# A change to a kernel

A Trainium2 kernel in raw Bass. Each change is traced through the code before it is run; then its result is given, and at the end why.

## The reference

~~~python
import numpy as np
import jax
import jax.numpy as jnp
def _softmax(x, axis=-1):
    return jax.nn.softmax(x, axis=axis)
def _gelu(x):
    return jax.nn.gelu(x, approximate=True)
def _silu(x):
    return jax.nn.silu(x)
def _sigmoid(x):
    return jax.nn.sigmoid(x)
def _layernorm(x, axis=-1, eps=1e-05):
    m = jnp.mean(x, axis=axis, keepdims=True)
    v = jnp.var(x, axis=axis, keepdims=True)
    return (x - m) / jnp.sqrt(v + eps)
def _scatter_add(tgt, idx, src, axis=0):
    return tgt.at[idx].add(src)
def _segment_sum(src, seg, n):
    return jax.ops.segment_sum(src, seg, n)
kernel_name = 'mk_decoder_postln_d1_seqx_r4_70ca60'
def setup_inputs(seed: int=0):
    np.random.seed(seed)
    _w = jnp.asarray
    def _rec_inputs():
        import jax
        import jax.numpy as jnp
        _rk = jax.random.key(seed)
        x = 7.22e-05 + 1 * jax.random.normal(jax.random.fold_in(_rk, 1), (64, 256, 256), jnp.float32)
        _lenS = 256 - jax.random.randint(jax.random.fold_in(_rk, 7), (64,), 0, max(1, 256 // 4) + 1, jnp.int32)
        _lenS2 = 77 - jax.random.randint(jax.random.fold_in(_rk, 8), (64,), 0, max(1, 77 // 4) + 1, jnp.int32)
        _ctx_1024P = jax.random.normal(jax.random.fold_in(_rk, 11), (64, 16, 256), jnp.float32)
        _ctx_1024c = jax.random.dirichlet(jax.random.fold_in(_rk, 511), 0.3 * jnp.ones((16,), jnp.float32), (64, 77))
        _ctx_1024t = jnp.einsum('bsk,bkd->bsd', _ctx_1024c, _ctx_1024P)
        _ctx_1024t = _ctx_1024t * jax.lax.rsqrt(jnp.mean(jnp.square(_ctx_1024t)) + 1e-12) * 0.953939
        ctx_1024 = 4.13588e-05 + 0.999923 * (_ctx_1024t + 0.3 * jax.random.normal(jax.random.fold_in(_rk, 611), (64, 77, 256), jnp.float32))
        return (x, ctx_1024)
    x, ctx_1024 = _rec_inputs()
    def _L0_attn_setup():
        import jax, jax.numpy as jnp
        import numpy as np
        N_HEAD = 16
        key = jax.random.key(seed)
        ks = jax.random.split(key, 9)
        B, S, E = (2, 512, 256)
        sd = 1.0 / np.sqrt(E)
        inp = {'x': jax.random.normal(ks[0], (B, S, E), dtype=jnp.float32), 'Wq': jax.random.normal(ks[1], (E, E), dtype=jnp.float32) * sd, 'bq': jnp.zeros((E,), dtype=jnp.float32), 'Wk': jax.random.normal(ks[2], (E, E), dtype=jnp.float32) * sd, 'bk': jnp.zeros((E,), dtype=jnp.float32), 'Wv': jax.random.normal(ks[3], (E, E), dtype=jnp.float32) * sd, 'bv': jnp.zeros((E,), dtype=jnp.float32), 'Wp': jax.random.normal(ks[4], (E, E), dtype=jnp.float32) * sd, 'bp': jnp.zeros((E,), dtype=jnp.float32)}
        return inp
    _L0_attn_all = _L0_attn_setup()
    _L0_attn_in = {k: v for k, v in _L0_attn_all.items() if k in ('Wq', 'bq', 'Wk', 'bk', 'Wv', 'bv', 'Wp', 'bp')}
    del _L0_attn_all
    def _L0_xattn_setup():
        import jax, jax.numpy as jnp
        import numpy as np
        NEG_INF = 1000000000.0
        key = jax.random.key(seed)
        kq, kv = jax.random.split(key)
        B, T, D = (4, 512, 256)
        query = jax.random.normal(kq, (B, T, D), dtype=jnp.float32)
        value = jax.random.normal(kv, (B, T, D), dtype=jnp.float32)
        return {'query': query, 'value': value}
    _L0_xattn_all = _L0_xattn_setup()
    _L0_xattn_in = {k: v for k, v in _L0_xattn_all.items() if k in ()}
    del _L0_xattn_all
    def _L0_ffn_setup():
        import jax, jax.numpy as jnp
        import numpy as np
        EPS = 1e-05
        @jax.custom_vjp
        def ste_quantize(w):
            scale = jnp.maximum(jnp.mean(jnp.abs(w)), EPS)
            return jnp.clip(jnp.round(w / scale), -1.0, 1.0)
        def _ste_fwd(w):
            return (ste_quantize(w), None)
        def _ste_bwd(_, g):
            return (g,)
        ste_quantize.defvjp(_ste_fwd, _ste_bwd)
        key = jax.random.key(seed)
        k1, k2 = jax.random.split(key)
        x = jax.random.normal(k1, (8, 2048, 256), dtype=jnp.float32)
        weight = jax.random.normal(k2, (256, 256), dtype=jnp.float32) * 0.02
        return {'x': x, 'weight': weight}
    _L0_ffn_all = _L0_ffn_setup()
    _L0_ffn_in = {k: v for k, v in _L0_ffn_all.items() if k in ('weight',)}
    del _L0_ffn_all
    return {'x': x, 'ctx_1024': ctx_1024, 'L0_attn_Wq': _L0_attn_in['Wq'], 'L0_attn_bq': _L0_attn_in['bq'], 'L0_attn_Wk': _L0_attn_in['Wk'], 'L0_attn_bk': _L0_attn_in['bk'], 'L0_attn_Wv': _L0_attn_in['Wv'], 'L0_attn_bv': _L0_attn_in['bv'], 'L0_attn_Wp': _L0_attn_in['Wp'], 'L0_attn_bp': _L0_attn_in['bp'], 'L0_ffn_weight': _L0_ffn_in['weight']}
def reference(x, ctx_1024, L0_attn_Wq, L0_attn_bq, L0_attn_Wk, L0_attn_bk, L0_attn_Wv, L0_attn_bv, L0_attn_Wp, L0_attn_bp, L0_ffn_weight):
    import jax
    import jax.numpy as jnp
    def _L0_attn_ref(x, Wq, bq, Wk, bk, Wv, bv, Wp, bp):
        import jax, jax.numpy as jnp
        import numpy as np
        N_HEAD = 16
        B, S, E = x.shape
        H = N_HEAD
        D = E // H
        def split(h):
            return h.reshape(B, S, H, D).transpose(0, 2, 1, 3)
        q = split(x @ Wq.T + bq)
        k = split(x @ Wk.T + bk)
        v = split(x @ Wv.T + bv)
        scale = 1.0 / jnp.sqrt(jnp.asarray(D, dtype=x.dtype))
        attn = jnp.einsum('bhsd,bhtd->bhst', q, k) * scale
        causal = jnp.tril(jnp.ones((S, S), dtype=bool))
        attn = jnp.where(causal[None, None], attn, jnp.asarray(-jnp.inf, dtype=attn.dtype))
        attn = jax.nn.softmax(attn, axis=-1)
        y = jnp.einsum('bhst,bhtd->bhsd', attn, v)
        y = y.transpose(0, 2, 1, 3).reshape(B, S, E)
        return y @ Wp.T + bp
    def _L0_xattn_ref(query, value):
        import jax, jax.numpy as jnp
        import numpy as np
        NEG_INF = 1000000000.0
        k = value
        scores = jnp.einsum('bqd,bkd->bqk', query, k)
        Tq, Tv = (scores.shape[-2], scores.shape[-1])
        causal_mask = jnp.tril(jnp.ones((Tq, Tv), dtype=bool))
        scores = scores - NEG_INF * (~causal_mask).astype(scores.dtype)
        weights = jax.nn.softmax(scores, axis=-1)
        result = jnp.einsum('bqv,bvd->bqd', weights, value)
        return result
    def _L0_ffn_ref(x, weight):
        import jax, jax.numpy as jnp
        import numpy as np
        EPS = 1e-05
        @jax.custom_vjp
        def ste_quantize(w):
            scale = jnp.maximum(jnp.mean(jnp.abs(w)), EPS)
            return jnp.clip(jnp.round(w / scale), -1.0, 1.0)
        def _ste_fwd(w):
            return (ste_quantize(w), None)
        def _ste_bwd(_, g):
            return (g,)
        ste_quantize.defvjp(_ste_fwd, _ste_bwd)
        w_ternary = ste_quantize(weight)
        scale = jnp.maximum(jnp.mean(jnp.abs(weight)), EPS)
        return jnp.einsum('bsi,oi->bso', x, w_ternary * scale)
    x = _layernorm(x + _L0_attn_ref(x, L0_attn_Wq, L0_attn_bq, L0_attn_Wk, L0_attn_bk, L0_attn_Wv, L0_attn_bv, L0_attn_Wp, L0_attn_bp), axis=-1)
    x = _layernorm(x + _L0_xattn_ref(x, ctx_1024), axis=-1)
    x = _layernorm(x + _L0_ffn_ref(x, L0_ffn_weight), axis=-1)
    return x
_drawn_inputs = setup_inputs
def setup_inputs(seed=0):
    import zlib
    import numpy as np
    out = dict(_drawn_inputs(seed))
    spreads = {'L0_attn_bq': (0.0, 0.1),
     'L0_attn_bk': (0.0, 0.1),
     'L0_attn_bv': (0.0, 0.1),
     'L0_attn_bp': (0.0, 0.1)}
    factors = {}
    for name, (base, spread) in spreads.items():
        noise = np.random.default_rng([zlib.crc32(name.encode()), seed]).standard_normal(out[name].shape)
        drawn = base * np.exp(spread * noise) if base else spread * noise
        out[name] = jnp.asarray(drawn.astype(out[name].dtype))
    for name, factor in factors.items():
        out[name] = (out[name] * factor).astype(out[name].dtype)
    return out
~~~

## The kernel

This version passes the check below. Parts that the changes do not touch are left out, as marked.

~~~python
from contextlib import ExitStack
import concourse.bass as bass
from concourse import mybir
F32 = mybir.dt.float32
F32R = mybir.dt.float32r
BF16 = mybir.dt.bfloat16
ALU = mybir.AluOpType
ACT = mybir.ActivationFunctionType
AX = mybir.AxisListType
P = 128
HEADS = 16
DH = 16
QUADS = 4
PB = 2
SLOTS = 24
HW = 32
NPARTS = 6
KROWS = NPARTS * DH
LEAD = 10
NEG = -1.0e30
EPS = 1e-5
def decoder_layer(nc, x, ctx_in, wq, bq, wk, bk, wv, bv, wp, bp, wf, out):
    B, S, E = x.shape
    C = ctx_in.shape[1]
    NP = B // PB
    T = S // P
    KT = PB * T
    EC = E // P
    TOK = PB * S
    CP = 80
    SCALE = float(DH) ** -0.5
# ... lines 32 to 35 left out
    with ExitStack() as ctx:
        def sb(name, shape, dt=F32):
            return ctx.enter_context(nc.sbuf_tensor(name, shape, dt))
        def bank(name):
            return ctx.enter_context(nc.psum_tensor(name, [P, 512], F32))
        class Signal:
            def __init__(self, name, per, step=1):
                self.sem = ctx.enter_context(nc.semaphore(name))
                self.per, self.step = per, step
            def value(self, pair, k):
                return pair * (self.per * self.step) + k * self.step
        def need(eng, signal, pair, k):
            v = signal.value(pair, k)
            if isinstance(v, int) and v <= 0:
                return
            eng.wait_ge(signal.sem, v)
        def need_apart(eng, signal, pair, k):
            v = signal.value(pair, k)
            if isinstance(v, int):
                return need(eng, signal, pair, k)
            v = eng.to_reg(v)
            eng.wait_ge(cst, CONSTANTS)
            eng.wait_ge(signal.sem, v)
        ps_av, ps_head = bank("ps_av"), bank("ps_head")
        ps_tail, ps_max, ps_st = ([bank(f"{n}{i}") for i in range(2)] for n in ("ps_tail", "ps_max", "ps_st"))
        ident = sb("ident", [P, P])
        ident_b = sb("ident_b", [P, P], BF16)
        causal_b = sb("causal_b", [P, 4, P], BF16)
        xmask = sb("xmask", [P, KT, C])
        neg_half = sb("neg_half", [P, KT])
        ones = sb("ones", [P, P])
        zeros = sb("zeros", [P, PB * T * 4])
        w_raw = sb("w_raw", [P, 5, EC, E])
        wT_hi = [sb(f"wT_hi{i}", [P, EC, E], F32R) for i in range(4)]
# ... lines 70 to 83 left out
        rest = sb("rest", [P, 2, TOK])
        stack = [sb(f"stack{i}", [P, HEADS, TOK], BF16) for i in range(2)]
        v_ext = sb("v_ext", [P, KT, HEADS, HW])
        rowmax = sb("rowmax", [P, 2, PB, T, 4])
        rowmax2 = sb("rowmax2", [P, 2, PB, 4])
        negmax = sb("negmax", [P, PB, T, 2, 4], BF16)
        negmax_t = sb("negmax_t", [8, TOK], BF16)
        probs = sb("probs", [P, 2, 6, 512])
        xres = sb("xres", [P, KT, E])
        ctx_sb = sb("ctx_sb", [C, PB, E])
        ctxT = sb("ctxT", [P, PB * EC, CP])
        y_sb = sb("y_sb", [P, QUADS, PB, S])
        rden = sb("rden", [P, KT, HEADS])
# ... lines 97 to 119 left out
        W_IN = 16 * 9
        w_in = Signal("w_in", 1, W_IN)
        x_in = Signal("x_in", 1, 16)
        xres_in = Signal("xres_in", 1, 16)
        ctx_landed = Signal("ctx_landed", 1, 16)
        stack_in = [[Signal(f"{n}_stack_in{q}", 4, 16) for n in "qk"] for q in range(QUADS)]
        mrow_in = [Signal(f"mrow_in{q}", 1, 16) for q in range(QUADS)]
        out_done = [Signal(f"out_done{b}", 1, 16) for b in range(PB)]
        mm_xT, mm_qk, mm_v = Signal("mm_xT", 2), Signal("mm_qk", 4), Signal("mm_v", 2)
        mm_mT, mm_ctxT = Signal("mm_mT", 4), Signal("mm_ctxT", 1)
        mm_max, mm_st, mm_av = Signal("mm_max", SLOTS), Signal("mm_st", SLOTS), Signal("mm_av", 8)
        mm_y, mm_ynT, mm_proj = Signal("mm_y", 4), Signal("mm_ynT", 2), Signal("mm_proj", 2)
        mm_h1T, mm_sc, mm_pT = Signal("mm_h1T", 2), Signal("mm_sc", 1), Signal("mm_pT", 1)
        mm_xav, mm_h2T, mm_ffn = Signal("mm_xav", 2), Signal("mm_h2T", 2), Signal("mm_ffn", 2)
        xT_hi_ok, qk_hi_ok, v_ok = Signal("xT_hi_ok", 2), Signal("qk_hi_ok", 4), Signal("v_ok", 2)
# ... lines 135 to 145 left out
        neghi_ok, negmax_ok = Signal("neghi_ok", 4), Signal("negmax_ok", 4)
        sel_ok, low_ok, xres_ok = Signal("sel_ok", SLOTS), Signal("low_ok", 4), Signal("xres_ok", 1)
        rstd_ok, shift_ok = Signal("rstd_ok", 3), Signal("shift_ok", 3)
        cst = ctx.enter_context(nc.semaphore("cst"))
        CONSTANTS = 10 + KT
        vcst = ctx.enter_context(nc.semaphore("vcst"))
        prep_mm = ctx.enter_context(nc.semaphore("prep_mm"))
        prep_hi = ctx.enter_context(nc.semaphore("prep_hi"))
        prep_lo = ctx.enter_context(nc.semaphore("prep_lo"))
        block = ctx.enter_context(nc.Block())
        def run(eng, iteration):
            iteration(-1, load=True, head=True)
            iteration(0, load=True, head=True, main=True)
            iteration(1, load=True, head=True, main=True, tail=True)
            iteration(2, load=True, head=True, main=True, tail=True, late=True)
            with eng.Fori(3, NP - 2) as p:
                iteration(p, load=True, head=True, main=True, tail=True, late=True)
            iteration(NP - 2, head=True, main=True, tail=True, late=True)
            iteration(NP - 1, main=True, tail=True, late=True)
            iteration(NP, tail=True, late=True)
            iteration(NP + 1, late=True)
        def max_unit(p, s, main, head):
            if s + LEAD < SLOTS:
                return (p, s + LEAD) if main else None
            return (p + 1, s + LEAD - SLOTS) if head else None
        MT_SLOT = {21: 0, 3: 1, 9: 2, 15: 3}
        STACK_SLOT = {0: ((3, 1),), 3: ((3, 0),), 9: ((0, 0),), 11: ((0, 1),),
                      14: ((1, 0),), 16: ((1, 1),), 19: ((2, 0),), 21: ((2, 1),)}
        X_SLOT, RES_SLOT, BIAS_SLOT = 4, 2, 3
        XT_SLOT, XT_HI_SLOT, XT_LO_SLOT = {3: 0, 4: 1}, {3.5: 0, 4: 1}, {3.5: 0, 4: 1}
        QK_SLOT = {5: (0, 0), 7.5: (0, 1), 14.5: (1, 0), 16: (1, 1)}
        QK_HI_SLOT = {5: (0, 0), 7.5: (0, 1), 14.5: (1, 0), 16: (1, 1)}
        QK_REST_SLOT = {5.5: (0, 0), 8: (0, 1), 14.5: (1, 0), 16.5: (1, 1)}
        QK_MID_SLOT = {6.5: (0, 0), 8.5: (0, 1), 16: (1, 0), 18.5: (1, 1)}
        QK_LOW_SLOT = {7: (0, 0), 10: (0, 1), 17: (1, 0), 20: (1, 1)}
        V_SLOT, V_READ_SLOT = {0: 0, 1.5: 1}, {0: 0, 2.5: 1}
        HEADS_SLOT, DIVIDE_SLOT = {6: (0, 1), 8: (2, 3)}, {6.5: (0, 1), 8.5: (2, 3)}
        YNT_SLOT, YNT_HI_SLOT, YNT_LO_SLOT = 10.5, 10.5, 10.5
        PROJ_SLOT, PROJ_READ_SLOT = {12: 0, 13: 1}, {12: 0, 13: 1}
        CTXT_SLOT, CTXT_READ_SLOT = 13, 13.5
        STATS_SLOT, POW_SLOT = {13.5: 0, 22: 1, 28.5: 2}, {14: 0, 24: 1, 29: 2}
        NORM_SLOT = {14: (0, 0), 15: (0, 1), 24.5: (1, 0), 25: (1, 1), 30.5: (2, 0), 36.5: (2, 1)}
        H1T_SLOT, H1T_READ_SLOT = 16.5, 16.5
        SCORE_SLOT, SCORE_MAX_SLOT, SOFTMAX_SLOT = 18, 18, 19.5
        PT_SLOT, PT_READ_SLOT, RSUM_SLOT = 20, 20.5, 21
        XAV_SLOT, XAV_READ_SLOT = 22, {22: (0, 1)}
        H2T_SLOT, H2T_HI_SLOT, H2T_LO_SLOT = 26.5, 26.5, 26.5
        FFN_SLOT, FFN_READ_SLOT = {28: 0, 28.5: 1}, {28: 0, 28.5: 1}
        STORE_SLOT = 39
        def stages(p, s, tail, late):
            return [(p - 2, s + SLOTS)] * late + [(p - 1, s)] * tail
        HI, HI_COPIES = (0, 2), (slice(1, 3), slice(3, 5))
        MID, MIDS, LOW = (3, 0), (slice(3, 6, 2), slice(0, 6, 5)), (4, 1)
        @block.sync
        def _(sp):
            sp.dma_start(xt[:, :, :], x_tiles[:, 0:KT, :]).then_inc(x_in.sem, 16)
            for i, w in enumerate((wq, wk, wv, wp, wf)):
                sp.dma_start(w_raw[:, i], w.rearrange("(c p) e -> p c e", p=P)).then_inc(w_in.sem, 16)
            with nc.allow_non_contiguous_dma(reason="biases by partition"):
                for i, b in enumerate((bq, bk)):
                    sp.dma_start(bqk[:, i, :], b.rearrange("(c p) -> p c", p=P)).then_inc(w_in.sem, 16)
                sp.dma_start(bv_col[:, :], bv.rearrange("(c p) -> p c", p=P)).then_inc(w_in.sem, 16)
            sp.dma_start(bp_row[:, :], bp.rearrange("(a e) -> a e", a=1)).then_inc(w_in.sem, 16)
            def copy_stack(q, i, pair):
                c = q // 2
                need_apart(sp, copies_ok, pair, 2 * c + i + 1)
                need_apart(sp, low_ok, pair, 2 * c + i + 1)
                need_apart(sp, mm_st, pair - 1, 6 * q + 6)
                for j in range(4):
                    h = 4 * q + j
                    r = h % 8
                    sp.dma_start(stack[i][0:KROWS, h, :], parts[i][DH * r:DH * r + DH, c, :, :])\
                        .then_inc(stack_in[q][i].sem, 16)
            def iteration(p, load=False, head=False, main=False, tail=False, late=False):
                for s in range(SLOTS):
                    if s == X_SLOT and load:
                        need_apart(sp, mm_xT, p + 1, 2)
                        sp.dma_start(xt[:, :, :], x_tiles[:, bass.ds((p + 2) * KT, KT), :])\
                            .then_inc(x_in.sem, 16)
                    if s == RES_SLOT and tail:
                        need_apart(sp, z_ok, p - 2, 2)
                        sp.dma_start(xres[:, :, :], x_tiles[:, bass.ds((p - 1) * KT, KT), :])\
                            .then_inc(xres_in.sem, 16)
                        need_apart(sp, mm_xav, p - 2, 2)
                        sp.dma_start(ctx_sb[:, :, :], ctx_rows[:, bass.ds((p - 1) * PB, PB), :])\
                            .then_inc(ctx_landed.sem, 16)
                    if s in MT_SLOT and (main if MT_SLOT[s] else head):
                        q, pair = MT_SLOT[s], p + (MT_SLOT[s] == 0)
                        need_apart(sp, mT_ok, pair, q + 1)
                        sp.dma_start(stack[0][KROWS:KROWS + 2, 4 * q:4 * q + 4, :], negmax_t[:, :])\
                            .then_inc(mrow_in[q].sem, 16)
                    for q, i in STACK_SLOT.get(s, ()):
                        if q == 3 and main:
                            copy_stack(q, i, p)
                        if q < 3 and head:
                            copy_stack(q, i, p + 1)
                    for pair, a in stages(p, s, tail, late):
                        if a == STORE_SLOT:
                            for b in range(PB):
                                need_apart(sp, norm_ok, pair, 5 + b)
                                sp.dma_start(out_tiles[:, bass.ds(pair * KT + T * b, T), :],
                                             o_sb[:, T * b:T * b + T, :]).then_inc(out_done[b].sem, 16)
            run(sp, iteration)
            for b in range(PB):
                sp.wait_ge(out_done[b].sem, 16 * NP)
        @block.gpsimd
        def _(pool):
            pool.memset(ident[:, :], 0.0).then_inc(cst, 1)
            pool.memset(ident_b[:, :], 0.0).then_inc(cst, 1)
            pool.memset(causal_b[:, :, :], 0.0).then_inc(cst, 1)
            pool.memset(xmask[:, :, :], 0.0).then_inc(cst, 1)
            pool.memset(neg_half[:, :], -0.5).then_inc(cst, 1)
            pool.memset(ones[:, :], 1.0).then_inc(cst, 1)
            pool.memset(zeros[:, :], 0.0).then_inc(cst, 1)
            pool.wait_ge(cst, 7)
            for m in (ident, ident_b):
                pool.affine_select(out=m[:, :], in_=m[:, :], compare_op=ALU.not_equal, fill=1.0, base=0,
                                   pattern=[[-1, P]], channel_multiplier=1).then_inc(cst, 1)
            pool.affine_select(out=causal_b[:, :, :], in_=causal_b[:, :, :], compare_op=ALU.is_ge, fill=NEG,
                               base=0, pattern=[[0, 4], [-1, P]], channel_multiplier=1).then_inc(cst, 1)
            for b in range(PB):
                for t in range(T):
                    k = T * b + t
                    pool.affine_select(out=xmask[:, k, :], in_=xmask[:, k, :], compare_op=ALU.is_ge,
                                       fill=-1.0e9, base=P * t, pattern=[[-1, C]],
                                       channel_multiplier=1).then_inc(cst, 1)
            def iteration(p, load=False, head=False, main=False, tail=False, late=False):
                for s in range(SLOTS):
                    if main:
# ... lines 275 to 279 left out
                        pool.affine_select(out=part, in_=part, compare_op=ALU.is_ge, fill=0.0, base=0,
                                           pattern=[[0, n], [1, P]], channel_multiplier=-1)\
                            .then_inc(sel_ok.sem, 1)
                    unit = max_unit(p, s, main, head)
                    if unit and unit[1] % 6 == 5:
                        pair, n = unit
                        q = n // 6
                        m = rowmax[:, q % 2]
                        need(pool, max2_ok, pair, q + 1)
                        need(pool, mm_mT, pair, q)
                        mx = m.rearrange("p b t j -> p (b t) j")
                        hi, lo = (negmax[:, :, :, i, :].rearrange("p b t j -> p (b t) j") for i in range(2))
                        pool.tensor_tensor(out=hi, in0=mx, in1=zeros[:, :].rearrange("p (k j) -> p k j", j=4),
                                           op=ALU.add).then_inc(neghi_ok.sem, 1)
                        need(pool, neghi_ok, pair, q + 1)
                        pool.tensor_tensor(out=lo, in0=mx, in1=hi, op=ALU.subtract).then_inc(negmax_ok.sem, 1)
                    if s == BIAS_SLOT and tail:
                        need(pool, xres_in, p - 1, 1)
                        if isinstance(p, int) and p == 1:
                            pool.wait_ge(prep_lo, 5)
                        pool.tensor_tensor(out=xres[:, :, :], in0=xres[:, :, :],
                                           in1=bias_bc[:, :].unsqueeze(1).to_broadcast([P, KT, E]),
# ... lines 302 to 320 left out
        def _(act):
            for i in range(5):
                act.wait_ge(prep_mm, i + 2)
                dst = wfT if i == 4 else wT_hi[i]
                act.activation(dst[:, :, :].rearrange("p c e -> p (c e)"), ps_tail[0][:, :] if i % 2 else ps_head[:, :],
                               ACT.Copy).then_inc(prep_hi, 1)
            def normalize(pair, ln, b, dst):
                need(act, shift_ok, pair, ln + 1)
                for k in (T * b, T * b + 1):
                    last = act.activation(dst[:, k, :], zs[ln % 2][:, k, :], ACT.Identity, bias=shift[:, k:k + 1],
                                          scale=rstd[:, k:k + 1])
                last.then_inc(norm_ok.sem, 1)
            def after_attention(pair, a):
                if a in NORM_SLOT:
                    ln, b = NORM_SLOT[a]
                    if ln == 2:
                        need(act, out_done[b], pair - 1, 1)
                    normalize(pair, ln, b, (h1, h2, o_sb)[ln])
                if a == YNT_HI_SLOT:
                    for c in range(EC):
                        need(act, mm_ynT, pair, c + 1)
                        act.activation(ynT_hi[:, c, :], ps_tail[c][:, :], ACT.Copy).then_inc(ynT_hi_ok.sem, 1)
                if a == CTXT_READ_SLOT:
                    need(act, mm_ctxT, pair, 1)
                    act.activation(ctxT[:, :, 0:C],
                                   ps_tail[0][:, 0:PB * EC * CP].rearrange("p (n c) -> p n c", c=CP)[:, :, 0:C],
                                   ACT.Copy).then_inc(ctxT_ok.sem, 1)
                if a == H1T_READ_SLOT:
                    for c in range(EC):
                        need(act, mm_h1T, pair, c + 1)
                        act.activation(h1T[:, c, :], ps_tail[c][:, :], ACT.Copy).then_inc(h1T_ok.sem, 1)
                if a == SOFTMAX_SLOT:
                    need(act, nmx_ok, pair, 1)
                    need(act, rsum_ok, pair - 1, 1)
                    for k in range(KT):
                        last = act.activation(p2[:, k, :], sc[:, k, :], ACT.Exp, bias=nmx[:, k:k + 1],
                                              accum_out=ssum[:, k:k + 1])
                    last.then_inc(p2_ok.sem, 1)
                if a == PT_READ_SLOT:
                    need(act, mm_pT, pair, 1)
                    act.activation(p2T[:, :], ps_tail[1][0:C, :], ACT.Copy).then_inc(p2T_ok.sem, 1)
                if a == H2T_HI_SLOT:
                    for c in range(EC):
                        need(act, mm_h2T, pair, c + 1)
                        act.activation(h2T_hi[:, c, :], ps_tail[c][:, :], ACT.Copy).then_inc(h2T_hi_ok.sem, 1)
            def iteration(p, load=False, head=False, main=False, tail=False, late=False):
                for s in range(SLOTS):
# ... lines 368 to 374 left out
                    if yq is not None and (tail if yq == 3 else main):
# ... lines 376 to 378 left out
                        act.activation(y_sb[:, yq, :, :].rearrange("p b s -> p (b s)"), ps_av[:, :],
                                       ACT.Copy).then_inc(y_ok.sem, 1)
                    if s in MT_SLOT and (main if MT_SLOT[s] else head):
                        q, pair = MT_SLOT[s], p + (MT_SLOT[s] == 0)
                        need(act, mm_mT, pair, q + 1)
                        need(act, mrow_in[(q - 1) % 4], pair - (q == 0), 1)
                        act.activation(negmax_t[:, :], ps_av[:, :].bitcast(BF16)[0:8, 0:TOK], ACT.Copy)\
                            .then_inc(mT_ok.sem, 1)
                    for t in (s, s + 0.5):
                        if t in QK_MID_SLOT and head:
# ... lines 389 to 391 left out
                            act.activation(parts[i][:, c, MIDS[i], :], rest[:, i:i + 1, :].to_broadcast([P, 2, TOK]),
                                           ACT.Copy).then_inc(mid_ok.sem, 1)
                        for pair, a in stages(p, t, tail, late):
                            after_attention(pair, a)
                        if t in XT_HI_SLOT and head:
                            c = XT_HI_SLOT[t]
                            need(act, mm_xT, p + 1, c + 1)
                            act.activation(xT_hi[:, c, :], ps_head[:, :], ACT.Copy).then_inc(xT_hi_ok.sem, 1)
                        if t in QK_HI_SLOT and head:
                            c, i = QK_HI_SLOT[t]
                            n = 2 * c + i + 1
                            need(act, mm_qk, p + 1, n)
                            for q in (2 * c, 2 * c + 1):
                                need(act, stack_in[q][i], p, 4)
                            act.activation(parts[i][:, c, HI[i], :], ps_head[:, :], ACT.Identity,
                                           bias=bqk[:, i, c:c + 1]).then_inc(qk_hi_ok.sem, 1)
                        if t in V_READ_SLOT and main:
# ... lines 409 to 411 left out
                            act.activation(v_ext[:, T * b:T * b + T, :, 0:DH].rearrange("p t h d -> p (t h) d"),
                                           ps_head[:, :].rearrange("p (n d) -> p n d", d=DH),
                                           ACT.Copy).then_inc(v_ok.sem, 1)
            run(act, iteration)
        @block.vector
        def _(dve):
            steps = [0]
            def step(ins):
                steps[0] += 1
                ins.then_inc(vcst, 1)
                dve.wait_ge(vcst, steps[0])
            dve.memset(v_ext[:, :, :, :], 0.0).then_inc(vcst, 1)
            dve.memset(stack[1][KROWS:KROWS + 2, :, :], 1.0).then_inc(vcst, 1)
            steps[0] = 2
            dve.wait_ge(vcst, 2)
            step(dve.memset(v_ext[:, :, :, DH:DH + 1], 1.0))
            dve.wait_ge(w_in.sem, W_IN)
            step(dve.tensor_reduce(wf_abs[:, :], w_raw[:, 4], axis=AX.XY, op=ALU.add,
# ... lines 430 to 445 left out
            dve.wait_ge(prep_mm, 7)
            dve.tensor_copy(bias_bc[:, :], ps_av[:, 0:E]).then_inc(prep_lo, 1)
            def statistics(pair, ln):
                for b in range(PB):
# ... lines 450 to 460 left out
            def after_attention(pair, a):
# ... lines 462 to 521 left out
                if a in STATS_SLOT:
                    statistics(pair, STATS_SLOT[a])
            def iteration(p, load=False, head=False, main=False, tail=False, late=False):
                for s in range(SLOTS):
                    unit = max_unit(p, s, main, head)
                    if unit:
# ... lines 528 to 532 left out
                        dve.tensor_reduce(rowmax2[:, q % 2, b, :] if u == 2 else rowmax[:, q % 2, b, u, :],
                                          ps_max[n % 2][:, :].rearrange("p (j c) -> p j c", c=P),
                                          axis=AX.X, op=ALU.max, negate=True).then_inc(max_ok.sem, 1)
                        if n % 6 == 5:
                            need(dve, max_ok, pair, n + 1)
# ... lines 538 to 562 left out
        def _(pe):
            def three_passes(dst, st_hi, st_lo, mv_hi, mv_lo, chunks):
                n = 0
                for c in range(chunks):
                    for a, m in ((st_hi, mv_hi), (st_hi, mv_lo), (st_lo, mv_hi)):
                        last = pe.matmul(dst, a(c), m(c), start=(n == 0), stop=(n == 3 * chunks - 1))
                        n += 1
                return last
            pe.wait_ge(cst, 9)
            pe.wait_ge(vcst, 4)
            pe.matmul(ps_av[:, 0:1], ones[:, :], wf_abs[:, :], start=True, stop=True).then_inc(prep_mm, 1)
            pe.wait_ge(w_in.sem, W_IN)
            def transpose_weights(i, src):
                dst = ps_tail[0] if i % 2 else ps_head
                for ci in range(EC):
                    for co in range(EC):
                        last = pe.transpose(dst[:, ci * E + co * P:ci * E + co * P + P],
                                            src[:, co, ci * P:(ci + 1) * P], ident[:, :])
                last.then_inc(prep_mm, 1)
            for i in range(4):
                if i >= 2:
                    pe.wait_ge(prep_lo, i - 1)
                transpose_weights(i, w_raw[:, i])
            pe.wait_ge(vcst, 12)
            pe.wait_ge(prep_lo, 4)
            transpose_weights(4, wf_q)
            n = 0
            for c in range(EC):
                for part in (wT_hi[3], wT_lo[3]):
                    pe.matmul(ps_av[:, 0:E], bv_bc[:, c, :], part[:, c, :].bitcast(F32), start=(n == 0), stop=False)
                    n += 1
            pe.matmul(ps_av[:, 0:E], ones[0:1, :], bp_row[:, :], start=False, stop=True).then_inc(prep_mm, 1)
            pe.wait_ge(prep_hi, 5)
            pe.wait_ge(prep_lo, 5)
            def after_attention(pair, a):
                if a in FFN_SLOT:
                    b = FFN_SLOT[a]
                    need(pe, h2T_lo_ok, pair, 2)
# ... lines 601 to 682 left out
            def iteration(p, load=False, head=False, main=False, tail=False, late=False):
                for s in range(SLOTS):
                    if main:
# ... lines 686 to 690 left out
                        for j in (range(4) if u == 2 else range(2 * u, 2 * u + 2)):
# ... lines 692 to 696 left out
                            last = pe.matmul(ps_st[s % 2][:, at:at + queries.stop - queries.start],
                                             stack[1][0:KROWS + 2, h, keys], stack[0][0:KROWS + 2, h, queries],
                                             start=True, stop=True)
                        last.then_inc(mm_st.sem, 1)
                    unit = max_unit(p, s, main, head)
                    if unit:
                        pair, n = unit
                        q, b, u = n // 6, n // 3 % 2, n % 3
                        if n % 6 == 0:
                            for i in range(2):
                                need(pe, stack_in[q][i], pair, 4)
                        need(pe, max_ok, pair, n - 1)
                        t0 = b * S
                        queries = slice(t0, t0 + P) if u == 0 else slice(t0 + P, t0 + S)
                        keys = slice(t0 + P, t0 + S) if u == 2 else slice(t0, t0 + P)
                        if u != 1:
                            pe.matmul(ps_max[n % 2][:, :], ident_b[:, :],
                                      causal_b[:, :, :].rearrange("p j c -> p (j c)"), start=True, stop=False)
                        for j in range(4):
                            h = 4 * q + j
                            last = pe.matmul(ps_max[n % 2][:, P * j:P * j + P], stack[0][0:KROWS, h, queries],
                                             stack[1][0:KROWS, h, keys], start=(u == 1), stop=(u == 1 or j == 3))
                        last.then_inc(mm_max.sem, 1)
                    av = {5: (0, 0), 8: (0, 1), 11: (1, 0), 14: (1, 1), 17: (2, 0), 20: (2, 1), 23: (3, 0),
                          2: (3, 1)}.get(s)
                    if av and (tail if s == 2 else main):
                        q, b = av
                        pair = p - (s == 2)
                        need(pe, sel_ok, pair, 6 * q + 3 * b + 3)
                        if q == 0:
                            need(pe, v_ok, pair, b + 1)
                        if b == 0:
                            need(pe, y_ok, pair, q)
                            if q < 3 or head:
                                need(pe, mT_ok, pair, q + 2)
                        for kb in range(T):
                            for j in range(4):
                                if kb == 0:
                                    pr = probs[:, q % 2, 3 * b + j // 2, S * (j % 2):S * (j % 2) + S]
                                else:
                                    pr = probs[:, q % 2, 3 * b + 2, P * j:P * j + P]
                                last = pe.matmul(ps_av[HW * j:HW * j + HW, b * S + kb * P:b * S + S],
                                                 v_ext[:, T * b + kb, 4 * q + j, :], pr,
                                                 start=(kb == 0), stop=(kb == 1), skip_group_check=True,
                                                 tile_position=(0, HW * j))
                        last.then_inc(mm_av.sem, 1)
                    if s in MT_SLOT and (main if MT_SLOT[s] else head):
                        q, pair = MT_SLOT[s], p + (MT_SLOT[s] == 0)
                        need(pe, negmax_ok, pair, q + 1)
                        need(pe, y_ok, pair, q - 1)
                        for b in range(PB):
                            for t in range(T):
                                at = (T * b + t) * P
                                last = pe.transpose(ps_av[:, :].bitcast(BF16)[0:8, at:at + P],
                                                    negmax[:, b, t, :, :].rearrange("p i j -> p (i j)"), ident_b[:, :])
                        last.then_inc(mm_mT.sem, 1)
                    for t in (s, s + 0.5):
                        for pair, a in stages(p, t, tail, late):
# ... lines 755 to 791 left out
_INS = ["x", "ctx_1024", "L0_attn_Wq", "L0_attn_bq", "L0_attn_Wk", "L0_attn_bk", "L0_attn_Wv", "L0_attn_bv",
        "L0_attn_Wp", "L0_attn_bp", "L0_ffn_weight"]
def kernel(**inputs):
# ... lines 795 to 800 left out
    for name in _INS:
        a = _np.ascontiguousarray(inputs[name])
        arrays[f"in_{name}"] = a
        args.append(nc.dram_tensor(f"in_{name}", a.shape, _mybir.dt.from_np(a.dtype), kind="ExternalInput").ap())
    shape = inputs["x"].shape
    args.append(nc.dram_tensor("out_0", shape, _mybir.dt.float32, kind="ExternalOutput").ap())
# ... lines 807 to 810 left out
~~~

## The check

Each version is built for the chip and then run in the instruction-level simulator with its race detector on. The run must end, and the outputs must be finite and agree with the reference within bounds. A version can fail by a data race, a semaphore race, a deadlock, NaN or inf, wrong values, a read of memory that it has not written, or a refusal by the build. The simulator fills memory that was never written with NaN and refuses most reads of bytes that still belong to an earlier tile. The race detector takes semaphore waits and drains, with what follows from them, as order. Queue order serves between TensorE's matmuls and transposes, except in the row-tile case below; on another engine it does not order a compute instruction's write after an earlier compute instruction's read, whatever the distance. It also counts as data races, when nothing orders them, two engines on one PSUM bank and 32-partition quadrant, reads included; two matmuls from different row tiles of one tiling mode into one bank and quadrant; and two Pool instructions in which different Q7 cores both read or both write the same 16 partitions, the cores being counted from each operand's start partition. A wait on an engine's compute instruction covers its earlier compute instructions. Most reads of SBUF or PSUM bytes last written under another tensor's name are refused, padding included.

## Change 1, to the kernel above

~~~diff
--- before.py
+++ after.py
@@ -17,8 +17,11 @@
 NPARTS = 6
 KROWS = NPARTS * DH
 LEAD = 10
-NEG = -1.0e30
 EPS = 1e-5
+LEVELS = 5
+MASK_LOW, MASK_HIGH = -16, 38
+KEY_EXP = [MASK_HIGH - 127 + i * (MASK_HIGH - MASK_LOW) for i in range(LEVELS)]
+QUERY_EXP = [127] + [MASK_LOW - e for e in KEY_EXP[:-1]]
 def decoder_layer(nc, x, ctx_in, wq, bq, wk, bk, wv, bv, wp, bp, wf, out):
     B, S, E = x.shape
     C = ctx_in.shape[1]
@@ -60,7 +63,8 @@
         ps_tail, ps_max, ps_st = ([bank(f"{n}{i}") for i in range(2)] for n in ("ps_tail", "ps_max", "ps_st"))
         ident = sb("ident", [P, P])
         ident_b = sb("ident_b", [P, P], BF16)
-        causal_b = sb("causal_b", [P, 4, P], BF16)
+        mask_rows = [sb(f"mask_rows{i}", [P, P], BF16) for i in range(2)]
+        zero_rows = sb("zero_rows", [2 * 4, TOK], BF16)
         xmask = sb("xmask", [P, KT, C])
         neg_half = sb("neg_half", [P, KT])
         ones = sb("ones", [P, P])
@@ -86,8 +90,8 @@
         v_ext = sb("v_ext", [P, KT, HEADS, HW])
         rowmax = sb("rowmax", [P, 2, PB, T, 4])
         rowmax2 = sb("rowmax2", [P, 2, PB, 4])
-        negmax = sb("negmax", [P, PB, T, 2, 4], BF16)
-        negmax_t = sb("negmax_t", [8, TOK], BF16)
+        negmax = sb("negmax", [P, P], BF16)
+        negmax_t = sb("negmax_t", [2 * 4 * KT, P], BF16)
         probs = sb("probs", [P, 2, 6, 512])
         xres = sb("xres", [P, KT, E])
         ctx_sb = sb("ctx_sb", [C, PB, E])
@@ -122,7 +126,7 @@
         x_in = Signal("x_in", 1, 16)
         xres_in = Signal("xres_in", 1, 16)
         ctx_landed = Signal("ctx_landed", 1, 16)
-        stack_in = [[Signal(f"{n}_stack_in{q}", 4, 16) for n in "qk"] for q in range(QUADS)]
+        stack_in = [[Signal(f"{n}_stack_in{q}", 4 + (n == "q"), 16) for n in "qk"] for q in range(QUADS)]
         mrow_in = [Signal(f"mrow_in{q}", 1, 16) for q in range(QUADS)]
         out_done = [Signal(f"out_done{b}", 1, 16) for b in range(PB)]
         mm_xT, mm_qk, mm_v = Signal("mm_xT", 2), Signal("mm_qk", 4), Signal("mm_v", 2)
@@ -147,7 +151,8 @@
         sel_ok, low_ok, xres_ok = Signal("sel_ok", SLOTS), Signal("low_ok", 4), Signal("xres_ok", 1)
         rstd_ok, shift_ok = Signal("rstd_ok", 3), Signal("shift_ok", 3)
         cst = ctx.enter_context(nc.semaphore("cst"))
-        CONSTANTS = 10 + KT
+        CONSTANTS = 12 + 2 * LEVELS + KT
+        mask_in = ctx.enter_context(nc.semaphore("mask_in"))
         vcst = ctx.enter_context(nc.semaphore("vcst"))
         prep_mm = ctx.enter_context(nc.semaphore("prep_mm"))
         prep_hi = ctx.enter_context(nc.semaphore("prep_hi"))
@@ -169,7 +174,7 @@
                 return (p, s + LEAD) if main else None
             return (p + 1, s + LEAD - SLOTS) if head else None
         MT_SLOT = {21: 0, 3: 1, 9: 2, 15: 3}
-        STACK_SLOT = {0: ((3, 1),), 3: ((3, 0),), 9: ((0, 0),), 11: ((0, 1),),
+        STACK_SLOT = {0: ((3, 1),), 3: ((3, 0),), 8: ((0, 0),), 9: ((0, 1),),
                       14: ((1, 0),), 16: ((1, 1),), 19: ((2, 0),), 21: ((2, 1),)}
         X_SLOT, RES_SLOT, BIAS_SLOT = 4, 2, 3
         XT_SLOT, XT_HI_SLOT, XT_LO_SLOT = {3: 0, 4: 1}, {3.5: 0, 4: 1}, {3.5: 0, 4: 1}
@@ -177,7 +182,7 @@
         QK_HI_SLOT = {5: (0, 0), 7.5: (0, 1), 14.5: (1, 0), 16: (1, 1)}
         QK_REST_SLOT = {5.5: (0, 0), 8: (0, 1), 14.5: (1, 0), 16.5: (1, 1)}
         QK_MID_SLOT = {6.5: (0, 0), 8.5: (0, 1), 16: (1, 0), 18.5: (1, 1)}
-        QK_LOW_SLOT = {7: (0, 0), 10: (0, 1), 17: (1, 0), 20: (1, 1)}
+        QK_LOW_SLOT = {7: (0, 0), 9: (0, 1), 17: (1, 0), 20: (1, 1)}
         V_SLOT, V_READ_SLOT = {0: 0, 1.5: 1}, {0: 0, 2.5: 1}
         HEADS_SLOT, DIVIDE_SLOT = {6: (0, 1), 8: (2, 3)}, {6.5: (0, 1), 8.5: (2, 3)}
         YNT_SLOT, YNT_HI_SLOT, YNT_LO_SLOT = 10.5, 10.5, 10.5
@@ -206,11 +211,19 @@
                     sp.dma_start(bqk[:, i, :], b.rearrange("(c p) -> p c", p=P)).then_inc(w_in.sem, 16)
                 sp.dma_start(bv_col[:, :], bv.rearrange("(c p) -> p c", p=P)).then_inc(w_in.sem, 16)
             sp.dma_start(bp_row[:, :], bp.rearrange("(a e) -> a e", a=1)).then_inc(w_in.sem, 16)
+            sp.wait_ge(cst, CONSTANTS)
+            for i, first in enumerate((KROWS + 2, KROWS)):
+                sp.dma_start(stack[i][first:P, :, :].rearrange("p h (t c) -> p (h t) c", c=P),
+                             mask_rows[i][first:P, :].unsqueeze(1).to_broadcast([P - first, HEADS * KT, P]))\
+                    .then_inc(mask_in, 16)
             def copy_stack(q, i, pair):
                 c = q // 2
+                need_apart(sp, mm_st, pair - 1, 6 * q + 6)
+                if i == 0:
+                    sp.dma_start(stack[0][KROWS:KROWS + 2, 4 * q:4 * q + 4, :], zero_rows[:, :])\
+                        .then_inc(stack_in[q][0].sem, 16)
                 need_apart(sp, copies_ok, pair, 2 * c + i + 1)
                 need_apart(sp, low_ok, pair, 2 * c + i + 1)
-                need_apart(sp, mm_st, pair - 1, 6 * q + 6)
                 for j in range(4):
                     h = 4 * q + j
                     r = h % 8
@@ -252,17 +265,29 @@
         def _(pool):
             pool.memset(ident[:, :], 0.0).then_inc(cst, 1)
             pool.memset(ident_b[:, :], 0.0).then_inc(cst, 1)
-            pool.memset(causal_b[:, :, :], 0.0).then_inc(cst, 1)
             pool.memset(xmask[:, :, :], 0.0).then_inc(cst, 1)
             pool.memset(neg_half[:, :], -0.5).then_inc(cst, 1)
             pool.memset(ones[:, :], 1.0).then_inc(cst, 1)
             pool.memset(zeros[:, :], 0.0).then_inc(cst, 1)
-            pool.wait_ge(cst, 7)
+            pool.memset(zero_rows[:, :], 0.0).then_inc(cst, 1)
+            pool.memset(mask_rows[0][:, :], 0.0).then_inc(cst, 1)
+            pool.memset(mask_rows[1][:, :], 0.0).then_inc(cst, 1)
+            pool.wait_ge(cst, 9)
             for m in (ident, ident_b):
                 pool.affine_select(out=m[:, :], in_=m[:, :], compare_op=ALU.not_equal, fill=1.0, base=0,
                                    pattern=[[-1, P]], channel_multiplier=1).then_inc(cst, 1)
-            pool.affine_select(out=causal_b[:, :, :], in_=causal_b[:, :, :], compare_op=ALU.is_ge, fill=NEG,
-                               base=0, pattern=[[0, 4], [-1, P]], channel_multiplier=1).then_inc(cst, 1)
+            mq, mk = (m[KROWS:P, :] for m in mask_rows)
+            for i in range(LEVELS):
+                pool.wait_ge(cst, 11 + 2 * i)
+                pool.affine_select(out=mq, in_=mq, compare_op=ALU.is_ge, fill=-(2.0 ** QUERY_EXP[LEVELS - 1 - i]),
+                                   base=2 * LEVELS - (LEVELS - 1 - i), pattern=[[1, P]],
+                                   channel_multiplier=-LEVELS).then_inc(cst, 1)
+                pool.affine_select(out=mk, in_=mk, compare_op=ALU.not_equal, fill=2.0 ** KEY_EXP[i],
+                                   base=2 * LEVELS - i, pattern=[[1, P]],
+                                   channel_multiplier=-LEVELS).then_inc(cst, 1)
+            pool.wait_ge(cst, 11 + 2 * LEVELS)
+            pool.memset(mask_rows[1][KROWS:KROWS + 2, :], 1.0).then_inc(cst, 1)
+            pool.wait_ge(cst, 12 + 2 * LEVELS)
             for b in range(PB):
                 for t in range(T):
                     k = T * b + t
@@ -288,7 +313,8 @@
                         need(pool, max2_ok, pair, q + 1)
                         need(pool, mm_mT, pair, q)
                         mx = m.rearrange("p b t j -> p (b t) j")
-                        hi, lo = (negmax[:, :, :, i, :].rearrange("p b t j -> p (b t) j") for i in range(2))
+                        hi, lo = (negmax[:, 4 * KT * i:4 * KT * i + 4 * KT].rearrange("p (j k) -> p k j", k=KT)
+                                  for i in range(2))
                         pool.tensor_tensor(out=hi, in0=mx, in1=zeros[:, :].rearrange("p (k j) -> p k j", j=4),
                                            op=ALU.add).then_inc(neghi_ok.sem, 1)
                         need(pool, neghi_ok, pair, q + 1)
@@ -382,7 +408,7 @@
                         q, pair = MT_SLOT[s], p + (MT_SLOT[s] == 0)
                         need(act, mm_mT, pair, q + 1)
                         need(act, mrow_in[(q - 1) % 4], pair - (q == 0), 1)
-                        act.activation(negmax_t[:, :], ps_av[:, :].bitcast(BF16)[0:8, 0:TOK], ACT.Copy)\
+                        act.activation(negmax_t[:, :], ps_av[:, :].bitcast(BF16)[0:2 * 4 * KT, 0:P], ACT.Copy)\
                             .then_inc(mT_ok.sem, 1)
                     for t in (s, s + 0.5):
                         if t in QK_MID_SLOT and head:
@@ -402,7 +428,7 @@
                             n = 2 * c + i + 1
                             need(act, mm_qk, p + 1, n)
                             for q in (2 * c, 2 * c + 1):
-                                need(act, stack_in[q][i], p, 4)
+                                need(act, stack_in[q][i], p, stack_in[q][i].per)
                             act.activation(parts[i][:, c, HI[i], :], ps_head[:, :], ACT.Identity,
                                            bias=bqk[:, i, c:c + 1]).then_inc(qk_hi_ok.sem, 1)
                         if t in V_READ_SLOT and main:
@@ -421,7 +447,7 @@
                 ins.then_inc(vcst, 1)
                 dve.wait_ge(vcst, steps[0])
             dve.memset(v_ext[:, :, :, :], 0.0).then_inc(vcst, 1)
-            dve.memset(stack[1][KROWS:KROWS + 2, :, :], 1.0).then_inc(vcst, 1)
+            dve.memset(negmax[:, :], 0.0).then_inc(vcst, 1)
             steps[0] = 2
             dve.wait_ge(vcst, 2)
             step(dve.memset(v_ext[:, :, :, DH:DH + 1], 1.0))
@@ -568,7 +594,7 @@
                         last = pe.matmul(dst, a(c), m(c), start=(n == 0), stop=(n == 3 * chunks - 1))
                         n += 1
                 return last
-            pe.wait_ge(cst, 9)
+            pe.wait_ge(cst, 11)
             pe.wait_ge(vcst, 4)
             pe.matmul(ps_av[:, 0:1], ones[:, :], wf_abs[:, :], start=True, stop=True).then_inc(prep_mm, 1)
             pe.wait_ge(w_in.sem, W_IN)
@@ -594,6 +620,7 @@
             pe.matmul(ps_av[:, 0:E], ones[0:1, :], bp_row[:, :], start=False, stop=True).then_inc(prep_mm, 1)
             pe.wait_ge(prep_hi, 5)
             pe.wait_ge(prep_lo, 5)
+            pe.wait_ge(mask_in, 32)
             def after_attention(pair, a):
                 if a in FFN_SLOT:
                     b = FFN_SLOT[a]
@@ -704,51 +731,45 @@
                         q, b, u = n // 6, n // 3 % 2, n % 3
                         if n % 6 == 0:
                             for i in range(2):
-                                need(pe, stack_in[q][i], pair, 4)
+                                need(pe, stack_in[q][i], pair, stack_in[q][i].per)
                         need(pe, max_ok, pair, n - 1)
                         t0 = b * S
                         queries = slice(t0, t0 + P) if u == 0 else slice(t0 + P, t0 + S)
                         keys = slice(t0 + P, t0 + S) if u == 2 else slice(t0, t0 + P)
-                        if u != 1:
-                            pe.matmul(ps_max[n % 2][:, :], ident_b[:, :],
-                                      causal_b[:, :, :].rearrange("p j c -> p (j c)"), start=True, stop=False)
+                        depth = KROWS if u == 1 else P
                         for j in range(4):
                             h = 4 * q + j
-                            last = pe.matmul(ps_max[n % 2][:, P * j:P * j + P], stack[0][0:KROWS, h, queries],
-                                             stack[1][0:KROWS, h, keys], start=(u == 1), stop=(u == 1 or j == 3))
+                            last = pe.matmul(ps_max[n % 2][:, P * j:P * j + P], stack[0][0:depth, h, queries],
+                                             stack[1][0:depth, h, keys], start=True, stop=True)
                         last.then_inc(mm_max.sem, 1)
-                    av = {5: (0, 0), 8: (0, 1), 11: (1, 0), 14: (1, 1), 17: (2, 0), 20: (2, 1), 23: (3, 0),
-                          2: (3, 1)}.get(s)
+                    av = {8: (0, (0, 1)), 14: (1, (0, 1)), 20: (2, (0, 1)), 23: (3, (0,)), 2: (3, (1,))}.get(s)
                     if av and (tail if s == 2 else main):
-                        q, b = av
+                        q, batches = av
                         pair = p - (s == 2)
-                        need(pe, sel_ok, pair, 6 * q + 3 * b + 3)
+                        need(pe, sel_ok, pair, 6 * q + 3 * batches[-1] + 3)
                         if q == 0:
-                            need(pe, v_ok, pair, b + 1)
-                        if b == 0:
+                            need(pe, v_ok, pair, 2)
+                        if batches[0] == 0:
                             need(pe, y_ok, pair, q)
                             if q < 3 or head:
                                 need(pe, mT_ok, pair, q + 2)
-                        for kb in range(T):
-                            for j in range(4):
-                                if kb == 0:
-                                    pr = probs[:, q % 2, 3 * b + j // 2, S * (j % 2):S * (j % 2) + S]
-                                else:
-                                    pr = probs[:, q % 2, 3 * b + 2, P * j:P * j + P]
-                                last = pe.matmul(ps_av[HW * j:HW * j + HW, b * S + kb * P:b * S + S],
-                                                 v_ext[:, T * b + kb, 4 * q + j, :], pr,
-                                                 start=(kb == 0), stop=(kb == 1), skip_group_check=True,
-                                                 tile_position=(0, HW * j))
-                        last.then_inc(mm_av.sem, 1)
+                        for b in batches:
+                            for kb in range(T):
+                                for j in range(4):
+                                    if kb == 0:
+                                        pr = probs[:, q % 2, 3 * b + j // 2, S * (j % 2):S * (j % 2) + S]
+                                    else:
+                                        pr = probs[:, q % 2, 3 * b + 2, P * j:P * j + P]
+                                    last = pe.matmul(ps_av[HW * j:HW * j + HW, b * S + kb * P:b * S + S],
+                                                     v_ext[:, T * b + kb, 4 * q + j, :], pr,
+                                                     start=(kb == 0), stop=(kb == 1), skip_group_check=True,
+                                                     tile_position=(0, HW * j))
+                            last.then_inc(mm_av.sem, 1)
                     if s in MT_SLOT and (main if MT_SLOT[s] else head):
                         q, pair = MT_SLOT[s], p + (MT_SLOT[s] == 0)
                         need(pe, negmax_ok, pair, q + 1)
                         need(pe, y_ok, pair, q - 1)
-                        for b in range(PB):
-                            for t in range(T):
-                                at = (T * b + t) * P
-                                last = pe.transpose(ps_av[:, :].bitcast(BF16)[0:8, at:at + P],
-                                                    negmax[:, b, t, :, :].rearrange("p i j -> p (i j)"), ident_b[:, :])
+                        last = pe.transpose(ps_av[:, :].bitcast(BF16)[:, 0:P], negmax[:, :], ident_b[:, :])
                         last.then_inc(mm_mT.sem, 1)
                     for t in (s, s + 0.5):
                         for pair, a in stages(p, t, tail, late):
~~~

### Trace

1. The diff, hunk by hunk.
- Constants: `NEG` goes; `LEVELS`, `KEY_EXP`, `QUERY_EXP` arrive.
- Buffers: `causal_b` is replaced by `mask_rows[0..1]` and `zero_rows`. `negmax` becomes [128,128] and `negmax_t` [32,128], both BF16.
- Semaphores: `stack_in[q][0]` gets 5 increments of 16 per pair. `CONSTANTS` is 12+10+4=26. `mask_in` is new.
- Slots: stack copies (0,0),(0,1) move to 8 and 9; `QK_LOW` (0,1) moves to 9.
- SP: two mask DMAs into `stack[i]`, a zero-row DMA per q, and the `mm_st` wait moved first.
- Pool: mask building and the new `hi`/`lo` layout.
- ACT: reads 32 rows by 128 columns of `ps_av`; waits use `.per`.
- DVE: the memset of `stack[1]` rows becomes a memset of `negmax`.
- PE: waits for `cst` 11 and `mask_in` 32; max matmuls of depth 128; AV batches merged; one transpose per q.

2. `cst` count. There are nine memsets (`ident`, `ident_b`, `xmask`, `neg_half`, `ones`, `zeros`, `zero_rows`, two `mask_rows`), then two selects: 11. Loop trip i waits for 11+2i and adds 2, so after i=4 the count is 21 = 11+2*5. The memset of rows 96:98 gives 22, and the wait is 12+10=22. Four `xmask` selects give 26, equal to `CONSTANTS`. PE's wait for 11 covers both identities and `ones`.

3. Pool cores. The memset `mask_rows[0][:, :]` starts at partition 0; the selects start at 96, so other cores write those rows. `pool.wait_ge(cst, 9)` and the wait for 11 lie between. The final memset of rows 96:98 follows the wait for 21. Ordered.

4. Mask values. `KEY_EXP` = -89, -35, 19, 73, 127; `QUERY_EXP` = 127, 73, 19, -35, -89. Let row r (0..31) be partition 96+r and g=r-2. The key select fills where c + 10 - i - 5r == 0, so c=5g+i holds 2^KEY[i]. The query select runs L=4 down to 0 and fills where c < 5g+L. Hence c<5g holds -2^127, c=5g+L-1 holds -2^QUERY[L], and c≥5g+4 holds 0. Thirty rows cover 150 columns, enough for 128; 25 rows would not reach key 127, but g=25 does.

5. Do the products mask rightly? Each key column has one nonzero mask row g. For query 5g+L-1 and key 5g+i the exponent is 38+54(i-L). At i=L it is 38, masked. At i=L-1, the diagonal, it is -16, a leak of 2^-16 in a maximum that serves as a softmax shift. Smaller i underflow toward zero. Query 5g+4 sees the whole group. The causal pattern is exact.

6. Overflow. For query c<5g the exponent is 38+54i: 38, 92, 146, 200, 254. From i=2 an fp32 product exceeds the range, so `ps_max` receives -inf. Does a NaN follow? Operands are all finite, every mask product is negative or zero, and finite terms are added, so no inf-inf or 0*inf arises. The only printed reader is `tensor_reduce(... op=ALU.max, negate=True)`. Key 0 of the block is visible to every query, so each row maximum is finite. Whether an infinite intermediate in PSUM is itself objected to is not shown by the code. The Trainium skill does not say that PE treats it specially. This stays the main risk.

7. Rows read by the deeper matmul. `stack[0][98:128]` and `stack[1][96:128]` come from the mask DMAs. PE waits for `mask_in` 32, the full total of the two. Row 96:98 of `stack[1]` is 1.0 from the last memset, as ST needs. `stack[0][96:98]` is zeroed by the new DMA, counted in `stack_in[q][0]`, on which PE waits for 5*16. SP waited for `cst` 26 before reading `zero_rows`. No unwritten byte is read.

8. Is the zero DMA ordered against earlier and later uses? It waits for `mm_st(pair-1, 6q+6)`; ST of that q is after its max on PE's queue, so both readers are done. The later mrow DMA waits for `mT_ok`, which follows `negmax_ok`, `max2_ok` and the max matmuls, which themselves waited for the zero DMA. Both write pairs are ordered.

9. Can the earlier increment confuse ACT's wait? ACT waits for 80(p+1) on `stack_in[q][0]`. The zero DMA of pair p+1 may start before that wait, since it no longer follows `copies_ok`. It does follow `mm_st` of pair p, which follows PE's wait for the same 80(p+1). So all needed increments have landed before the extra one can start, and no partial sum can stand in. At p=-1 the value is -80+80=0 and is skipped. PE and ACT both use `.per` in printed lines.

10. The layout of the maxima. `hi` column is 4j+k, `lo` is 16+4j+k, k=2b+t. After the transpose, row 16i+4j+k holds 128 tokens. The DMA destination [2,4,512] read flat is i, j, 128k+c. These agree. The old DMA also joined unequal shapes, [8,512] to [2,4,512]; now the last dims are 128 and 512, with equal counts of 4096. Each side's partition is still its dim 0.

11. `negmax[:, 32:128]` is memset by DVE before `vcst` 4, which PE awaits. Pool's first write waits for `max2_ok` from DVE, a later DVE instruction, so it too is ordered. The transposed zeros in rows 32:128 are never read.

12. The transpose now writes all four quadrants of `ps_av`. MT q=2 at slot 9 needs `y_ok` 1, after AV q0 at 8. MT q=3 at 15 needs 2, after AV q1 at 14. MT q=0 of the next pair at 21 needs 4(p+1)-1, thus y q2 after AV at 20. MT q=1 at 3 needs 4p, after AV at 2. Every y value is out first. The prologue use of `ps_av` is closed by `prep_lo` 5.

13. Merged AV. q0 at slot 8 waits for `sel_ok` 6, v_ok 2 (last read at slot 2.5), `mT_ok` 2 (slot 3). Two increments per q keep the total at 8. With q=3, slot 23 waits for 6*3+3=21 and slot 2 for 24. The exp that reuses q0's probs belongs to slot 12, later than 8. In each column tile kb=0 starts and kb=1 accumulates before the next batch starts, so bits cleared belong to finished sums. The left-out y and exp lines cannot be checked.

14. Deadlock through the moved copies? SP at 8 waits for low n=1 (slot 7) and `mm_st` 6 (slot 5). At 9 MT comes first, then low n=2 at 9, fed by mid at 8.5. None of these needs the mrow DMA of slot 9. PE needs stack q0 only from slot 14.

15. Max banks: each j is its own group, `start=True, stop=True`, in distinct columns. Clearing bits keeps finished data. All depths start at partition 0 and exceed 64, one row tile.

16. Weighing. SBUF shrinks by 64 bytes. No race, stall or unwritten read was found. The riskiest new read is rows 96:128 of `stack[0]`, closed by `mask_in` 32 and the wait for `stack_in[q][i].per`. The residual doubts are the -inf in `ps_max`, harmless to the maximum since key 0 is visible, and the inner runs of the mrow DMA. The forecast is a pass.

Verdict before the run: it passes the check (chance of passing: 66 in 100).

### Result

The version produced NaN or inf.

~~~text
NonfiniteError: ps_max0 has 18800 nonfinite elements, 28.6865234375%
~~~

## Trying a fix

Step 6 found it. The 18800 nonfinite elements of `ps_max0` are 4700 per head over four heads, exactly its mask products of exponent 146 and more, those inside a group included. A repair must keep `MASK_HIGH` plus four steps below 128.

~~~diff
--- before.py
+++ after.py
@@ -20,5 +20,5 @@
 EPS = 1e-5
 LEVELS = 5
-MASK_LOW, MASK_HIGH = -16, 38
+MASK_LOW, MASK_HIGH = -16, 12
 KEY_EXP = [MASK_HIGH - 127 + i * (MASK_HIGH - MASK_LOW) for i in range(LEVELS)]
 QUERY_EXP = [127] + [MASK_LOW - e for e in KEY_EXP[:-1]]
~~~

The step becomes 28: `KEY_EXP` runs from -115 to -3 and `QUERY_EXP` from 127 to 15, all normal in BF16. The largest product is -2^124, finite. Masked scores still fall by at least 4096, far beyond these inputs' scores, and the diagonal leak stays 2^-16. No count or size changes. A later fault may still be hidden, in the mrow layout or the merged AV against left-out exp lines; a pass is likely. Chance of passing: 85 in 100.

The patched version passed the check.

The pass confirms that finite mask products remove the fault; the patched version was not run on a chip. The patch cures it and keeps the mask rows, the deeper matmul and the merged AV. It gives up margin: a masked score falls by at least 2^12 instead of 2^38, enough for the inputs checked. Both `ps_max` banks take the new constants, so no other place needs mending.

## Why change 1 failed

The check counts an infinite value in a PSUM bank on the way as a failure, not only one in an output; the message shows this. An fp32 product of two powers of two is infinite once its exponents sum to 128 or more. Before the change, `NEG` of -1.0e30 entered once through `ident_b`, a finite product.

On a chip (not run), likely only the checker objects: operands are finite, mask products are never positive, and key 0 stays visible, so the printed `op=ALU.max` reader should find a finite value.

The trace in hindsight. Step 6 computed "38, 92, 146, 200, 254" and that "`ps_max` receives -inf", then left it open "whether an infinite intermediate in PSUM is itself objected to". The constants and `depth = KROWS if u == 1 else P` make the inf certain at the first unit before the run; that it fails the check there is confirmed by the message, since the printed check names NaN or inf without limiting it to outputs.

Step 6 also listed only queries before the group. Step 5's own formula 38+54(i-L) gives the missing cases: 146 and 200 at L=1, 146 at L=2. Step 5 was right about which keys are masked, but its "Smaller i underflow toward zero" is false for two of the three cases: its formula gives exponents -70 and -124, both normal in fp32, and only -178 underflows. These products and the diagonal leak are harmless in a maximum that serves only as a shift. Step 16 kept the certain inf as a residual doubt, below a `mask_in` read that was already closed. The doubt about the inner runs of the mrow DMA concerns lines that the patched version keeps and that passed with it.

To carry over. When a mask is moved into a matmul as products of powers of two, take the largest sum of a query and a key exponent over the pairs that meet. A sum of 128 or more is an fp32 inf, which this check rejects in PSUM even if a later max would drop it.
